# A change to a kernel

A Trainium2 kernel in raw Bass. Each change is traced through the code before it is run; then its result is given, and at the end why.

## The inputs

The reference program's inputs, by name, type and shape:

~~~text
L0_attn_x: float32 [2, 1024, 512]
L0_attn_wq: float32 [512, 512]
L0_attn_wk: float32 [512, 512]
L0_attn_wv: float32 [512, 512]
L0_attn_wo: float32 [512, 512]
L0_ffn_W_base: float32 [512, 512]
L0_ffn_b_base: float32 [512]
L0_ffn_W_router: float32 [8, 512]
L0_ffn_A_stack: float32 [8, 16, 512]
L0_ffn_B_stack: float32 [8, 512, 16]
~~~

## The kernel

This version passes the check below. Parts that the changes do not touch are left out, as marked.

~~~python
from contextlib import ExitStack
import numpy as np
import concourse.bass as bass
from concourse import mybir
F32 = mybir.dt.float32
F32R = mybir.dt.float32r
BF16 = mybir.dt.bfloat16
U32 = mybir.dt.uint32
ACT = mybir.ActivationFunctionType
ALU = mybir.AluOpType
AX = mybir.AxisListType
P = 128
B, S, D = 2, 1024, 512
H, HD = 32, 16
E, R = 8, 16
ER = E * R
KT = D // P
CHUNK = 512
CHUNKS = S // CHUNK
TPC = CHUNK // P
NCH = B * CHUNKS
QH = 4
NG = H // QH
ROUNDS = B * NG
GW = QH * HD
TT = S // P
PARTS = 3
SLOTS = 6
KROWS = SLOTS * HD
MROWS = KROWS + 2
THETA = 10000.0
EPS = 1e-5
SCALE = float(HD) ** -0.5
LORA_SCALE = 32.0 / R
MASKED = -1e30
RING = 3
FLIGHT = 2
PC = 4
TILES = B * TT
K_WEIGHTS, V_WEIGHTS = 1, 3
STATS_AT = 0
WEIGHT_TURNS = KT + 3
STAGED = 16 * (4 + KT)
def max_tasks():
    tasks = []
    for i in [*range(TPC, TT), *range(TPC)]:
        width = (i + 1) * P
        for part, w in enumerate([min(width, CHUNK)] + ([width - CHUNK] if width > CHUNK else [])):
            per = min(QH, CHUNK // w)
            per = 1 if per == 3 else per
            for h in range(0, QH, per):
                tasks.append((i, part, h, per, w))
    return tasks
def preln_block(nc, x, wq, wk, wv, wo, w_base, b_base, w_router, a_stack, b_stack, cos_t, sin_t, consts, out):
    tasks = max_tasks()
    NT = len(tasks)
    units = [(1, j) for j in range(TT)] + [(0, j) for j in range(TPC)]
    NU = len(units)
    assert NU % RING == 0 and NT % 2 == 0 and ROUNDS % RING == 1
    last_of = {1: TT - 1, 0: TPC - 1}
    width = [CHUNK - max(0, j - c * TPC) * P for c, j in units]
    pieces_of_work = [(u, k) for u in range(1, NU) for k in range(3)]
    spans = [width[u] if k < 2 else width[u - 1] for u, k in pieces_of_work]
    LATE = sum(t[0] >= TPC for t in tasks)
    FIRST = 2
    extras, given = {"begin": [*range(FIRST)]}, FIRST
    for k, piece in enumerate(pieces_of_work):
        upto = max(given, NT * sum(spans[:k + 1]) // sum(spans))
        here = []
        for f in range(given, upto):
            here.append(f)
            if f == LATE + 2:
                here.append("M1")
        if piece == (3, 2):
            here.append("R")
        given = upto
        extras[piece] = here
    extras["end"] = ["M0"]
    order = [e for here in extras.values() for e in here]
    turn_of = {e: k for k, e in enumerate(e for e in order if e != "R")}
    TURNS = len(turn_of)
    FIRST_TURNS = NT + 2
    BANKS = 3
    between = [("V", t) for t in range(TPC)] + [("W", g) for g in range(KT)]
    late_turns = [("W", g) for g in range(KT, WEIGHT_TURNS)]
    for f in range(NT):
        between.append(f)
        if f % 4 == 3 and late_turns:
            between.append(late_turns.pop(0))
        if f == LATE + 2:
            between.append("M1")
    between.append("M0")
    assert not late_turns
    ring_order = [e for e in between if not isinstance(e, tuple)]
    assert given == NT and RING % BANKS == 0
    with ExitStack() as ctx:
        def sb(name, shape, dt=F32):
            return ctx.enter_context(nc.sbuf_tensor(name, shape, dt))
        def sem(name):
            return ctx.enter_context(nc.semaphore(name))
        v_all = sb("v_all", [P, TT, ROUNDS * GW])
# ... lines 102 to 104 left out
        mask_k = sb("mask_k", [P, P], BF16)
        wo_hl = sb("wo_hl", [P, 2, KT, D], F32R)
        wb_hl = sb("wb_hl", [P, 2, KT, D], F32R)
        ar_hl = sb("ar_hl", [P, 2, KT, ER + E], F32R)
# ... lines 109 to 117 left out
        KB = 256
        def slicer(tensor):
            return lambda at, n: tensor[:, int(at * KB):int((at + n) * KB)]
        with ExitStack() as stage:
            def own(name, shape, dt=F32):
                return stage.enter_context(nc.sbuf_tensor(name, shape, dt))
            w_hl = own("w_hl", [P, 2, 3, KT, D], F32R)
            xT_hl = own("xT_hl", [P, 2, 2, KT, CHUNK], F32R)
            region = slicer(own("arena1", [P, 44 * KB]))
        xin = region(0, 8).rearrange("p (t d) -> p t d", t=TPC)
# ... lines 128 to 132 left out
        with ExitStack() as stage:
            region = slicer(stage.enter_context(nc.sbuf_tensor("arena2", [P, 124 * KB], F32)))
# ... lines 135 to 140 left out
        att = region(92, 32).rearrange("p (k n) -> p k n", k=KT * B)
        wo_st = region(8, 8).rearrange("p (k n) -> p k n", k=KT)
        a_st = region(32, 2)
        b_st = region(34, 2).rearrange("p (o e r) -> p o e r", o=KT, e=E)
        r_st = region(36, 2)[0:E]
        with ExitStack() as stage:
            stage.enter_context(nc.sbuf_tensor("last_slot", [P, 8 * KB], F32))
            at_hl = stage.enter_context(nc.sbuf_tensor("at_hl", [P, FLIGHT, 2, KT, P], F32R))
            xnT_hl = stage.enter_context(nc.sbuf_tensor("xnT_hl", [P, FLIGHT, 2, KT, P], F32R))
            hT_hl = stage.enter_context(nc.sbuf_tensor("hT_hl", [P, FLIGHT, 2, P], F32R))
            region = slicer(stage.enter_context(nc.sbuf_tensor("arena3", [P, 17 * KB], F32)))
# ... lines 152 to 154 left out
        ps = ctx.enter_context(nc.psum_tensor("ps", [P, 8, 512], F32))
        outs = nc.dram_tensor("outs", [ROUNDS, QH, 2 * HD, S], F32).ap()
        recs = nc.dram_tensor("recs", [ROUNDS, QH, S], F32).ap()
        pieces = nc.dram_tensor("pieces", [2, PARTS, ROUNDS, QH, HD, S], BF16).ap()
# ... lines 159 to 174 left out
        comb1 = small[:, 240:272].rearrange("p (u n) -> p u n", u=4)
        consts_loaded, staged_wb, staged = sem("consts_loaded"), sem("staged_wb"), sem("staged")
        weights_loaded = [sem(f"weights_loaded{w}") for w in range(3)]
        wh_ready, wl_ready, wl_ready_pool = sem("wh_ready"), sem("wl_ready"), sem("wl_ready_pool")
        xh_ready, wth_ready, tr_high = sem("xh_ready"), sem("wth_ready"), sem("tr_high")
        tables_loaded = [sem(f"tables_loaded{c}") for c in range(CHUNKS)]
        x_loaded = sem("x_loaded")
# ... lines 182 to 186 left out
        dve_step = sem("dve_step")
        tp_ready, xT_ready = sem("tp_ready"), sem("xT_ready")
        qk_ready, qf_ready = sem("qk_ready"), sem("qf_ready")
        v_ready, v_copied = sem("v_ready"), sem("v_copied")
        t1_ready, ro_ready, p1_ready, r1_ready, p2_ready, p3_ready = (
# ... lines 192 to 212 left out
        TP, QK = (0, 1), (2, 3, 4, 5)
        def v_bank(k, t):
            return 2 if k == NCH - 1 and t == TPC - 1 else (7, 6)[t % 2]
        KS_BANK, RING_BANK, O_BANK = 0, 4, 7
        BASE, WO_BANK, XT_BANK, HT_BANK, AR_BANK = 0, 2, 4, 5, 6
        MAXIMA_DONE = BANKS + FIRST_TURNS + (ROUNDS - 1) * TURNS
        PV_DONE = RING + ROUNDS * NU
        PERIOD = 2 * RING
        LOOPED = (ROUNDS - 1 - RING) // PERIOD * PERIOD
        assert LOOPED == 2 * PERIOD
        def tile_of(n):
            return n % NG // 2 * B + n // NG
        def looped_tile(i, u):
            return i * (tile_of(PERIOD + u) - tile_of(u)) + tile_of(u)
        def turn(n, e):
            if isinstance(n, int) and n == -1:
                return ring_order.index(e)
            return n * TURNS + (FIRST_TURNS + turn_of[e])
        def ring_bank(n, s, e):
            if isinstance(n, int):
                return RING_BANK + turn(n, e) % BANKS
            return RING_BANK + (FIRST_TURNS + s * TURNS + turn_of[e]) % BANKS
        def all_steps(eng, step, after={}):
            for t in range(FLIGHT):
                step(t, t)
                if t in after:
                    after[t]()
            with eng.Fori(0, (TILES - 2 * FLIGHT) // FLIGHT) as i:
                for u in range(FLIGHT):
                    step(i * FLIGHT + FLIGHT + u, u)
            for t in range(TILES - FLIGHT, TILES + 2):
                step(t, t % FLIGHT)
        def has(t, ahead):
            return not isinstance(t, int) or 0 <= t + ahead < TILES
        def att_tile(t):
            return att.rearrange("p (k b) n -> p k (b n)", b=B)[:, :, bass.ds(t * P, P)]
        def weight_turn(g):
            bank = ps[:, TP[g % 2]]
            if g < KT:
                return wb_hl[:, :, g], bank
            if g == KT:
                return ar_hl[:, :, :, 0:ER], bank.rearrange("p (k n) -> p k n", k=KT)
            if g == KT + 1:
                return ar_hl[:, :, :, ER:ER + E], bank[:, 0:KT * E].rearrange("p (k n) -> p k n", k=KT)
            return bt_hl[:], bank
        def alone(eng):
            eng.sem_inc(carried, 1)
# ... lines 260 to 262 left out
        def _(sp):
# ... lines 264 to 276 left out
            def load_round(n, s):
                for qk, dst, use in ((0, qs, (0, 0, 0, 1, 1, 2)), (1, ks, (0, 1, 2, 0, 1, 0))):
                    for slot, part in enumerate(use):
                        src = pieces[qk, part].rearrange("n h d t -> d n h t")[:, bass.ds(n, 1)].rearrange("d n h t -> d (n h) t")
                        if qk == 0:
                            src = src.rearrange("d h (c t) -> d c h t", c=CHUNKS)
                        sp.dma_start(dst[HD * slot:HD * (slot + 1), s], src).then_inc(stack_loaded[s], 16)
            def next_x(k):
                if k <= NCH:
                    sp.wait_ge(tp_ready, TPC * k)
                if k < NCH:
                    sp.dma_start(xin, xrows[k]).then_inc(x_loaded, 16)
                elif k == NCH:
                    sp.dma_start(wb_st, w_base.rearrange("(o p) n -> p o n", p=P)).then_inc(staged_wb, 16)
            next_x(1)
            for k in range(NCH):
                b, c = k // CHUNKS, k % CHUNKS
                for m in range(2 * KT):
                    t = 2 * KT * k + m
                    if k == NCH - 1 and m == 2 * KT - 2:
                        sp.wait_ge(qk_ready, NCH * 2 * KT)
                        load_round(0, 0)
                    sp.wait_ge(p3_ready, 2 + t + 1)
# ... lines 300 to 302 left out
                next_x(k + 2)
            sp.dma_start(a_st, a_stack.rearrange("e r n -> (e r) n")).then_inc(staged, 16)
            sp.dma_start(r_st, w_router).then_inc(staged, 16)
            for o in range(KT):
                sp.dma_start(b_st[:, o], b_stack[:, o * P:(o + 1) * P, :].rearrange("e p r -> p e r")).then_inc(staged, 16)
            sp.dma_start(wo_st, wo.rearrange("(k p) n -> p k n", p=P)).then_inc(staged, 16)
            sp.dma_start(bias[:], b_base.partition_broadcast(P)).then_inc(staged, 16)
            def load_rows(n, s, c):
                sp.wait_ge(bank_emptied, BANKS + turn(n - 1, ("M0", "M1")[c]) + 1)
                for a in range(2):
                    sp.dma_start(qs[KROWS + a:KROWS + a + 1, s, c].rearrange("p h (i t) -> p (h i) t", t=P),
                                 mrow[0:QH * TPC, c, a, :]).then_inc(rows_loaded[c], 16)
            def store_outputs(n, cc):
                sp.wait_ge(o_copied, 2 * n + cc + 2)
                alone(sp)
                c = CHUNKS - 1 - cc
                dst = outs[bass.ds(n, 1), :, :, c * CHUNK:(c + 1) * CHUNK].rearrange("n h r q -> (n h r) q")
                sp.dma_start(dst, ot[:, cc]).then_inc(ot_stored[cc], 16)
            def load_outputs(n, tile, half):
                sp.wait_ge(divided, n + 1)
                alone(sp)
                for cc in range(CHUNKS):
                    sp.wait_ge(ot_stored[cc], 16 * (n + 2))
                alone(sp)
                src = outs[bass.ds(n, 1)]
                dst = att[half * GW:(half + 1) * GW, bass.ds(tile, 1)].rearrange("p o n -> p (o n)")
                sp.dma_start(dst, src[:, :, 0:HD].rearrange("n h d q -> (n h) d q")).then_inc(att_loaded[half], 16)
                sp.wait_ge(rec_ready, n + 1)
                alone(sp)
                sp.dma_start(rc[:], src[:, :, HD].rearrange("n h (x w) -> (n h) x w", x=P // QH)).then_inc(dens_loaded, 16)
            def spread_reciprocals(n, half):
                sp.wait_ge(rec_ready, n + 2)
                alone(sp)
                flat = recs[bass.ds(n, 1)].rearrange("n h q -> (n h) q")
                sp.dma_start(flat.rearrange("h (x w) -> h x w", x=P // QH), rc[:]).then_inc(rec_stored, 16)
                sp.wait_ge(rec_stored, 16 * (n + 1))
                alone(sp)
                src = flat.unsqueeze(1).broadcast_to([QH, HD, S])
                sp.dma_start(rcb[half * GW:(half + 1) * GW], src).then_inc(rcb_loaded[half], 16)
            def sp_round(n, u, tile, load=True):
                load_rows(n + 1, (u + 1) % RING, 1)
                store_outputs(n, 0)
                load_rows(n + 1, (u + 1) % RING, 0)
                store_outputs(n, 1)
                load_outputs(n, tile, u % 2)
                if load:
                    sp.wait_ge(pv_done, RING + NU * (n + 1))
                    load_round(n + RING, u % RING)
                spread_reciprocals(n, u % 2)
            for s in range(PC):
                sp.wait_ge(stored[s], 16 * (1 + NCH * 2 * KT // PC))
            sp.wait_ge(v_copied, 2 + TPC * NCH)
            sp.wait_ge(wt_copied, WEIGHT_TURNS)
            sp.wait_ge(wo_low, 1)
            load_round(1, 1)
# ... lines 358 to 384 left out
        def _(pool):
            nc.gpsimd.memset(mhalf, -0.5).then_inc(half_ready, 1)
            pool.sem_inc(p3_ready, 2)
            nc.gpsimd.memset(rc[:], 1.0).then_inc(dens_loaded, 16)
            pool.sem_inc(divided, 2)
            pool.wait_ge(half_ready, 1)
            def low_weights(w):
                pool.wait_ge(wh_ready, w + 1)
                nc.gpsimd.tensor_tensor(w_hl[:, 1, w], w_raw[:, w], w_hl[:, 0, w].bitcast(F32), ALU.subtract).then_inc(
                    wl_ready_pool, 1)
            def rstd_of(k):
                pool.wait_ge(aggr_done, k + 1)
                nc.gpsimd.tensor_scalar(veps, mv[:, :, 1], EPS, 1.0, ALU.add, ALU.mult).then_inc(eps_added, 1)
                pool.wait_ge(eps_added, k + 1)
                nc.gpsimd.tensor_tensor(rstd, veps, mhalf, ALU.pow).then_inc(rstd_ready, 1)
            rstd_of(0)
            for k in range(NCH):
                c = k % CHUNKS
                if k + 1 < NCH:
                    rstd_of(k + 1)
                pool.wait_ge(tables_loaded[c], 32)
                for m in range(2 * KT + 2):
                    t = k * 2 * KT + m
                    if m < 2 * KT:
                        pool.wait_ge(qf_ready, t + 1)
                        pool.wait_ge(r1_ready, t + 1)
                        nc.gpsimd.tensor_tensor(ro[:, m % 2], qf[:, m % 2], cs[:, 0, c * CHUNK:(c + 1) * CHUNK],
                                                ALU.mult).then_inc(t1_ready, 1)
                    if m >= 2:
                        pool.wait_ge(p2_ready, t - 1)
                        v = (m - 2) % PC
                        nc.gpsimd.tensor_tensor(pc[:, v, 2], r1[:, m % 2], pc[:, v, 1], ALU.subtract).then_inc(p3_ready, 1)
                    if k == 0 and m in (K_WEIGHTS, V_WEIGHTS):
                        low_weights(1 if m == K_WEIGHTS else 2)
            pool.wait_ge(qk_ready, NCH * 2 * KT)
            pool.wait_ge(p3_ready, 2 + NCH * 2 * KT)
            nc.gpsimd.memset(ks[KROWS:MROWS, 0], 1.0).then_inc(ones_set, 1)
            pool.wait_ge(ones_set, 1)
            pool.wait_ge(wth_ready, 2)
            nc.gpsimd.tensor_tensor(wo_hl[:, 1], wo_st, wo_hl[:, 0].bitcast(F32), ALU.subtract).then_inc(wo_low, 1)
            pool.wait_ge(wt_copied, KT)
            pool.wait_ge(v_copied, 2 + TPC * NCH)
            nc.gpsimd.memset(vs[:, :, :, :, HD:2 * HD], 1.0).then_inc(ones_set, 1)
            def gather_v(n, s):
                src = v_all[:, :, bass.ds(n * GW, GW)].rearrange("p j (h d) -> p j h d", h=QH)
                nc.gpsimd.tensor_copy(vs[:, s, :, :, 0:HD], src).then_inc(vs_ready, 1)
            def divide(n, tile, half):
                pool.wait_ge(att_loaded[half], (n - half) * 8 + 16)
                pool.wait_ge(rcb_loaded[half], (n - half) * 8 + 16)
                pool.wait_ge(divided, n + 2)
                rows = slice(half * GW, (half + 1) * GW)
                a = att[rows, bass.ds(tile, 1)].rearrange("p o n -> p (o n)")
                nc.gpsimd.tensor_tensor(a, a, rcb[rows], ALU.mult).then_inc(divided, 1)
            def pool_round(n, u, tile, gather=True):
                if gather:
                    pool.wait_ge(pv_done, RING + NU * (n + 1))
                    pool.wait_ge(divided, n + 2)
                    gather_v(n + RING, u % RING)
                pool.wait_ge(vs_ready, n + RING + 1 if gather else ROUNDS)
                divide(n, tile, u % 2)
            for n in range(RING):
                gather_v(n, n)
            pool.wait_ge(vs_ready, RING)
            pool.wait_ge(wt_copied, WEIGHT_TURNS)
            nc.gpsimd.memset(ks[KROWS:MROWS, 1:RING], 1.0).then_inc(ones_set, 1)
            pool.wait_ge(ones_set, 3)
# ... lines 451 to 455 left out
            def divide_last():
                pool.wait_ge(x1b_ready, FLIGHT + FLIGHT)
                divide(ROUNDS - 1, tile_of(ROUNDS - 1), (ROUNDS - 1) % 2)
                pool.wait_ge(divided, 2 + ROUNDS)
                pool.sem_inc(tiles_there, TT)
            def low_att(t, u):
                pool.wait_ge(ath_ready, t + 1)
                nc.gpsimd.tensor_tensor(at_hl[:, u, 1], att_tile(t), at_hl[:, u, 0].bitcast(F32), ALU.subtract).then_inc(
                    atl_ready, 1)
            def pool_step(t, u):
                if has(t, 1):
                    low_att(t + 1, (u + 1) % FLIGHT)
                if has(t, 0):
                    pool.wait_ge(aggr3, t + 1)
                    alone(pool)
                    nc.gpsimd.tensor_scalar(veps[:, u:u + 1], mv[:, u, 1:2], EPS, 1.0, ALU.add, ALU.mult).then_inc(eps3, 1)
                    pool.wait_ge(eps3, t + 1)
                    nc.gpsimd.tensor_tensor(rstd[:, u:u + 1], veps[:, u:u + 1], mhalf[:, 0:1], ALU.pow).then_inc(rstd3, 1)
                    pool.wait_ge(y_read, t + 1)
                    nc.gpsimd.tensor_tensor(x1b[:, u], x1[:, u], bias[:], ALU.add).then_inc(x1b_ready, 1)
# ... lines 476 to 481 left out
        def _(act):
            act.sem_inc(v_copied, 2)
            def high_weights(w):
                act.wait_ge(weights_loaded[w], 16)
                nc.scalar.copy(w_hl[:, 0, w], w_raw[:, w]).then_inc(wh_ready, 1)
            def high_x(k, t):
                act.wait_ge(tp_ready, k * TPC + t + 1)
                nc.scalar.copy(xT_hl[:, k % 2, 0, :, t * P:(t + 1) * P],
                               ps[:, TP[t % 2]].rearrange("p (k n) -> p k n", k=KT)).then_inc(xh_ready, 1)
            def copy_v(k, t):
                act.wait_ge(v_ready, k * TPC + t + 1)
                nc.scalar.copy(v_all[:, k % CHUNKS * TPC + t, k // CHUNKS * D:(k // CHUNKS + 1) * D], ps[:, v_bank(k, t)]).then_inc(
                    v_copied, 1)
            high_weights(0)
            for t in range(TPC):
                high_x(0, t)
            for k in range(NCH):
                for m in range(2 * KT + 2):
                    t = k * 2 * KT + m
                    if m < 2 * KT:
                        act.wait_ge(qk_ready, t + 1)
                        nc.scalar.copy(qf[:, m % 2], ps[:, QK[m % 4]]).then_inc(qf_ready, 1)
                    if 1 <= m <= 2 * KT:
                        v = (m - 1) % PC
                        act.wait_ge(ro_ready, t)
                        act.wait_ge(stored[v], 16 + 16 * (k * (2 * KT // PC) + (m - 1) // PC))
                        nc.scalar.copy(pc[:, v, 0], ro[:, (m - 1) % 2]).then_inc(p1_ready, 1)
                    if m >= 2:
                        act.wait_ge(r1_ready, t + 1)
                        nc.scalar.copy(pc[:, (m - 2) % PC, 1], r1[:, m % 2]).then_inc(p2_ready, 1)
                    if k == 0 and m in (K_WEIGHTS, V_WEIGHTS):
                        high_weights(1 if m == K_WEIGHTS else 2)
                if k + 1 < NCH:
                    copy_v(k, 0)
                    copy_v(k, 1)
                    high_x(k + 1, 0)
                    high_x(k + 1, 1)
                    copy_v(k, 2)
                    high_x(k + 1, 2)
                    high_x(k + 1, 3)
                    copy_v(k, 3)
            for e in between:
                if e in range(NT) or e in ("M1", "M0"):
                    continue
                kind, g = e
                if kind == "V":
                    copy_v(NCH - 1, g)
                else:
                    act.wait_ge(wt_ready, g + 1)
                    dst, src = weight_turn(g)
                    nc.scalar.copy(dst[:, 0], src).then_inc(wth_ready, 1)
                if e == ("W", 0):
                    act.wait_ge(staged, STAGED)
                    nc.scalar.copy(wo_hl[:, 0], wo_st).then_inc(wth_ready, 1)
            def exps(n, u, slot):
                c, j = units[u]
                w = CHUNK - max(0, j - c * TPC) * P
                for hp in range(2):
                    act.wait_ge(k_scores, 2 * NU * n + 2 * u + hp + 1)
                    if hp == 0:
                        act.wait_ge(pv_done, NU * n + u + 1)
                    nc.scalar.activation(pr[:, slot, 2 * hp:2 * hp + 2, 0:w], ps[:, KS_BANK + 2 * hp:KS_BANK + 2 * hp + 2, 0:w],
                                         ACT.Exp, scale=SCALE).then_inc(exp_done, 1)
            def copy_output(n, cc, done):
                act.wait_ge(pv_done, RING + NU * n + done)
                act.wait_ge(ot_stored[cc], 16 * (n + 1))
                nc.scalar.copy(ot[:, cc], ps[:, O_BANK]).then_inc(o_copied, 1)
            def act_round(n):
                for u in range(1, NU):
                    exps(n, u, u % RING)
                    if u == TT:
                        copy_output(n, 0, TT)
                if not (isinstance(n, int) and n == ROUNDS - 1):
                    exps(n + 1, 0, 0)
                copy_output(n, 1, NU)
            def high_att(t, u):
                act.wait_ge(tiles_there, t + 1)
                nc.scalar.copy(at_hl[:, u, 0], att_tile(t)).then_inc(ath_ready, 1)
            act.sem_inc(exp_done, 2)
            act.sem_inc(o_copied, 1)
            exps(0, 0, 0)
            with act.Fori(0, (ROUNDS - 1) // RING) as i:
                for u in range(RING):
                    act_round(i * RING + u)
            act_round(ROUNDS - 1)
            def act_step(t, u):
                w = (u + 1) % FLIGHT
                if has(t, 1):
                    if not (isinstance(t, int) and t == 0):
                        act.wait_ge(wo_ready, t)
                    high_att(t + 1, w)
                if has(t, -2):
                    act.wait_ge(hT_ready, t - 1)
                    nc.scalar.copy(hT_hl[:, u, 0], ps[:, HT_BANK, 0:P]).then_inc(hh_ready, 1)
                if has(t, -1):
                    act.wait_ge(gap_ready, t)
                    nc.scalar.activation(ex[:, w:w + 1], gap[:, w:w + 1], ACT.Exp).then_inc(ex_ready, 1)
                if has(t, 0):
                    act.wait_ge(xnT_ready, t + 1)
                    nc.scalar.copy(xnT_hl[:, u, 0], ps[:, XT_BANK].rearrange("p (k n) -> p k n", k=KT)).then_inc(xnh_ready, 1)
            high_att(0, 0)
            all_steps(act, act_step)
        @block.vector
        def _(dve):
            steps = [0]
            def link(ins, base):
                steps[0] += 1
                ins.then_inc(dve_step, 1)
                dve.wait_ge(dve_step, base + steps[0])
            dve.sem_inc(r1_ready, 2)
            swap = [l ^ 1 for l in range(32)]
            def moments_of(k):
                dve.wait_ge(x_loaded, 16 * (k + 1))
                for t in range(TPC):
                    nc.vector.bn_stats(stats[:, t], xin[:, t]).then_inc(stats_done, 1)
                for t in range(TPC):
                    dve.wait_ge(stats_done, k * TPC + t + 1)
                    last = nc.vector.bn_aggr(mv[:, t], stats[:, t])
                last.then_inc(aggr_done, 1)
            def normal_of(k):
                dve.wait_ge(rstd_ready, k + 1)
                for t in range(TPC):
                    nc.vector.tensor_scalar(xin[:, t], xin[:, t], mv[:, t, 0:1], rstd[:, t:t + 1],
                                            ALU.subtract, ALU.mult).then_inc(xn_ready, 1)
            def low_x(k):
                for t in range(TPC):
                    dve.wait_ge(xh_ready, k * TPC + t + 1)
                    cols = slice(t * P, (t + 1) * P)
                    nc.vector.tensor_tensor(xT_hl[:, k % 2, 1, :, cols], ps[:, TP[t % 2]].rearrange("p (k n) -> p k n", k=KT),
                                            xT_hl[:, k % 2, 0, :, cols].bitcast(F32), ALU.subtract).then_inc(xT_ready, 1)
            moments_of(0)
            dve.wait_ge(consts_loaded, 16)
            nc.vector.tensor_copy(ident_b[:], ident)
            nc.vector.tensor_copy(mask_q[:], cst[:, P:2 * P])
            nc.vector.tensor_copy(mask_k[:], cst[:, 2 * P:3 * P]).then_inc(consts_ready, 1)
            normal_of(0)
            dve.wait_ge(wh_ready, 1)
            nc.vector.tensor_tensor(w_hl[:, 1, 0], w_raw[:, 0], w_hl[:, 0, 0].bitcast(F32), ALU.subtract).then_inc(wl_ready, 1)
            low_x(0)
            for k in range(NCH):
                c = k % CHUNKS
                if k + 1 < NCH:
                    moments_of(k + 1)
                dve.wait_ge(tables_loaded[c], 32)
                for m in range(2 * KT + 1):
                    t = k * 2 * KT + m
                    s = m % 2
                    if m < 2 * KT:
                        dve.wait_ge(qf_ready, t + 1)
                        link(nc.vector.stream_shuffle(sw[:, s], qf[:, s], swap), 0)
                        link(nc.vector.tensor_tensor(sw[:, s], sw[:, s], cs[:, 1, c * CHUNK:(c + 1) * CHUNK], ALU.mult), 0)
                        dve.wait_ge(t1_ready, t + 1)
                        nc.vector.tensor_tensor(ro[:, s], ro[:, s], sw[:, s], ALU.add).then_inc(ro_ready, 1)
                    if m >= 1:
                        v = (m - 1) % 2
                        dve.wait_ge(p1_ready, t)
                        dve.wait_ge(p3_ready, t)
                        nc.vector.tensor_tensor(r1[:, v], ro[:, v], pc[:, (m - 1) % PC, 0], ALU.subtract).then_inc(r1_ready, 1)
                    if k + 1 < NCH and m == STATS_AT:
                        normal_of(k + 1)
                if k + 1 < NCH:
                    low_x(k + 1)
            base2 = steps[0]
            steps[0] = 0
            dve.sem_inc(bank_emptied, BANKS)
            def maximum(n, s, e):
                i, part, h, per, w = tasks[e]
                dve.wait_ge(bank_filled, turn(n, e) + 1)
                src = ps[:, ring_bank(n, s, e), 0:per * w].rearrange("p (h n) -> p h n", h=per)
                if i < TPC:
                    nc.vector.tensor_reduce(nm[:, 0, h:h + per, i], src, AX.X, ALU.max, negate=True).then_inc(bank_emptied, 1)
                else:
                    nc.vector.tensor_reduce(mxp[:, h:h + per, i - TPC, part], src, AX.X, ALU.max).then_inc(bank_emptied, 1)
                    if e == LATE - 1:
                        dve.wait_ge(bank_emptied, BANKS + turn(n, e) + 1)
                        nc.vector.tensor_reduce(nm[:, 1], mxp[:], AX.X, ALU.max, negate=True).then_inc(nm_ready, 1)
            def split_rows(n, s, e, m):
                c = ("M0", "M1").index(e)
                dve.wait_ge(bank_filled, turn(n, e) + 1)
                if not (isinstance(m, int) and m == 0):
                    dve.wait_ge(rows_loaded[c], m * 32)
                rows = ps[0:QH * TPC, ring_bank(n, s, e), 0:P]
                nc.vector.tensor_copy(mrow[0:QH * TPC, c, 0], rows).then_inc(m1_ready, 1)
                dve.wait_ge(m1_ready, 2 * m + 2 - c)
                nc.vector.tensor_tensor(mrow[0:QH * TPC, c, 1], rows, mrow[0:QH * TPC, c, 0], ALU.subtract).then_inc(
                    bank_emptied, 1)
            def reciprocals(n):
                dve.wait_ge(dens_loaded, 16 * (n + 2))
                alone(dve)
                nc.vector.reciprocal(rc[:], rc[:]).then_inc(rec_ready, 1)
            for e in between:
                if e in ("M1", "M0"):
                    split_rows(-1, -1, e, 0)
                elif e in range(NT):
                    maximum(-1, -1, e)
                elif e[0] == "W":
                    g = e[1]
                    dve.wait_ge(wth_ready, g + 1 + (g > 0))
                    dst, src = weight_turn(g)
                    nc.vector.tensor_tensor(dst[:, 1], src, dst[:, 0].bitcast(F32), ALU.subtract).then_inc(wt_copied, 1)
            with dve.Fori(0, (ROUNDS - 1) // RING) as i:
                for u in range(RING):
                    n = i * RING + u
                    for e in order:
                        if e in ("M1", "M0"):
                            split_rows(n, u, e, n + 1)
                        elif e == "R":
                            reciprocals(n - 1)
                        else:
                            maximum(n, u, e)
            dve.sem_inc(x1_ready, FLIGHT)
            dve.sem_inc(h_ready, FLIGHT)
            dve.sem_inc(y_read, FLIGHT)
            reciprocals(ROUNDS - 2)
            dve.wait_ge(xr_loaded, 16)
            dve.wait_ge(staged, STAGED)
            def moments(t, u, base):
                dve.wait_ge(x1b_ready, t + 1)
                dve.wait_ge(wo_ready, t + 1)
                nc.vector.tensor_tensor(x1[:, u], ps[:, WO_BANK + u], residual(t), ALU.add).then_inc(x1_ready, 1)
                dve.wait_ge(x1_ready, FLIGHT + t + 1)
                link(nc.vector.bn_stats(stats[:, u], x1[:, u]), base)
                alone(dve)
                nc.vector.bn_aggr(mv[:, u], stats[:, u]).then_inc(aggr3, 1)
            def residual(t):
                return xrf[:, t * D:(t + 1) * D] if isinstance(t, int) else xrf[:, bass.ds(t * D, D)]
            def top_two(t, u, base):
                dve.wait_ge(ar_ready, t + 1)
                link(nc.vector.tensor_copy(lg[:, u], ps[:, AR_BANK + u, ER:ER + E]), base)
                alone(dve)
                link(nc.vector.max(top[:, u], lg[:, u]), base)
                nc.vector.tensor_tensor(gap[:, u:u + 1], top[:, u, 1:2], top[:, u, 0:1], ALU.subtract).then_inc(gap_ready, 1)
                link(nc.vector.max_index(topi[:, u], top[:, u], lg[:, u]), base)
                link(nc.vector.tensor_copy(idxf[:, u], topi[:, u, 0:2]), base)
            def weigh(t, u, base):
                dve.wait_ge(ex_ready, t + 1)
                link(nc.vector.tensor_scalar(den[:, u:u + 1], ex[:, u:u + 1], 1.0, 1.0 / LORA_SCALE, ALU.add, ALU.mult), base)
                link(nc.vector.reciprocal(w0[:, u:u + 1], den[:, u:u + 1]), base)
                link(nc.vector.tensor_tensor(w1[:, u:u + 1], w0[:, u:u + 1], ex[:, u:u + 1], ALU.mult), base)
                link(nc.vector.tensor_scalar(comb0[:, u], iota, idxf[:, u, 0:1], w0[:, u:u + 1], ALU.is_equal, ALU.mult), base)
                link(nc.vector.tensor_scalar(comb1[:, u], iota, idxf[:, u, 1:2], w1[:, u:u + 1], ALU.is_equal, ALU.mult), base)
                link(nc.vector.tensor_tensor(comb[:, u], comb0[:, u], comb1[:, u], ALU.add), base)
                nc.vector.tensor_tensor(h3[:, u].rearrange("p (e r) -> p e r", e=E),
                                        ps[:, AR_BANK + u, 0:ER].rearrange("p (e r) -> p e r", e=E),
                                        comb[:, u].unsqueeze(2).broadcast_to([P, E, R]), ALU.mult).then_inc(h_ready, 1)
            LINKS = (1, 3 + 1, 6)
            def dve_step_of(t, u):
                w = (u + 1) % FLIGHT
                steps[0] = 0
                first = isinstance(t, int) and t == 0
                base = base2 if first else t * sum(LINKS) + (base2 + LINKS[0] - sum(LINKS))
                if has(t, 0):
                    moments(t, u, base)
                if has(t, -2):
                    dve.wait_ge(hh_ready, t - 1)
                    nc.vector.tensor_tensor(hT_hl[:, u, 1], ps[:, HT_BANK, 0:P], hT_hl[:, u, 0].bitcast(F32), ALU.subtract).then_inc(
                        hl_ready, 1)
                if has(t, -1):
                    top_two(t - 1, w, base)
                if has(t, 0):
                    dve.wait_ge(rstd3, t + 1)
                    nc.vector.tensor_scalar(xn[:, u], x1[:, u], mv[:, u, 0:1], rstd[:, u:u + 1],
                                            ALU.subtract, ALU.mult).then_inc(xn3, 1)
                if has(t, -1):
                    weigh(t - 1, w, base)
# ... lines 747 to 751 left out
                if has(t, 0):
                    dve.wait_ge(xnh_ready, t + 1)
                    nc.vector.tensor_tensor(xnT_hl[:, u, 1], ps[:, XT_BANK].rearrange("p (k n) -> p k n", k=KT),
                                            xnT_hl[:, u, 0].bitcast(F32), ALU.subtract).then_inc(xnl_ready, 1)
            def stored_before(t, u):
                return (t - u) * (16 // FLIGHT)
            all_steps(dve, dve_step_of, {0: lambda: reciprocals(ROUNDS - 1)})
        @block.tensor
        def _(pe):
            mm, tr = nc.tensor.matmul, nc.tensor.transpose
            pe.wait_ge(consts_loaded, 16)
            def three_products(out_ap, stationary, moving, first, last_of_group):
                for p, (a, b) in enumerate(((0, 0), (0, 1), (1, 0))):
                    done = mm(out_ap, stationary(a), moving(b), start=first and p == 0, stop=last_of_group and p == 2)
                return done
            def transpose_x(k, t):
                pe.wait_ge(xn_ready, k * TPC + t + 1)
                if k * TPC + t >= 2:
                    pe.wait_ge(xT_ready, k * TPC + t - 1)
                for kt in range(KT):
                    last = tr(ps[:, TP[t % 2], kt * P:(kt + 1) * P], xin[:, t, kt * P:(kt + 1) * P], ident)
                last.then_inc(tp_ready, 1)
            def project_v(k, t):
                pe.wait_ge(v_copied, k * TPC + t + 1)
                for kt in range(KT):
                    last = three_products(ps[:, v_bank(k, t)], lambda a: xT_hl[:, k % 2, a, kt, t * P:(t + 1) * P],
                                          lambda a: w_hl[:, a, 2, kt], kt == 0, kt == KT - 1)
                last.then_inc(v_ready, 1)
            for t in range(TPC):
                transpose_x(0, t)
            for k in range(NCH):
                pe.wait_ge(xT_ready, k * TPC + TPC)
                for m in range(2 * KT):
                    if k == 0 and m == 0:
                        pe.wait_ge(wl_ready, 1)
                    if k == 0 and m == KT:
                        pe.wait_ge(wl_ready_pool, 1)
                    if k > 0 or m >= 4:
                        pe.wait_ge(qf_ready, k * 2 * KT + m - 3)
                    for kt in range(KT):
                        last = three_products(ps[:, QK[m % 4]],
                                              lambda a: w_hl[:, a, m // KT, kt, (m % KT) * P:(m % KT + 1) * P],
                                              lambda a: xT_hl[:, k % 2, a, kt], kt == 0, kt == KT - 1)
                    last.then_inc(qk_ready, 1)
                if k == 0:
                    pe.wait_ge(wl_ready_pool, 2)
                if k + 1 < NCH:
                    project_v(k, 0)
                    project_v(k, 1)
                    transpose_x(k + 1, 0)
                    transpose_x(k + 1, 1)
                    project_v(k, 2)
                    transpose_x(k + 1, 2)
                    transpose_x(k + 1, 3)
                    project_v(k, 3)
            def transpose_weights(g):
                if g == 0:
                    pe.wait_ge(staged_wb, 16)
                if g == KT:
                    pe.wait_ge(staged, STAGED)
                if g >= 2:
                    pe.wait_ge(wt_copied, g - 1)
                bank = ps[:, TP[g % 2]]
                for o in range(KT):
                    if g < KT:
                        last = tr(bank[:, o * P:(o + 1) * P], wb_st[:, o, g * P:(g + 1) * P], ident)
                    elif g == KT:
                        last = tr(bank[:, o * P:(o + 1) * P], a_st[:, o * P:(o + 1) * P], ident)
                    elif g == KT + 1:
                        last = tr(bank[:, o * E:(o + 1) * E], r_st[:, o * P:(o + 1) * P], cst[0:E, 0:E])
                    else:
                        last = tr(bank[:, o * P:(o + 1) * P], b_st[:, o].rearrange("p e r -> p (e r)"), ident)
                last.then_inc(wt_ready, 1)
# ... lines 825 to 846 left out
            def times_v(n, s, u):
                c, j = units[u]
                q0 = max(0, j - c * TPC) * P
                pe.wait_ge(exp_done, 2 + 2 * NU * n + 2 * u + 2)
                if u == 0:
                    pe.wait_ge(vs_ready, n + 1)
                if j == 0:
                    pe.wait_ge(o_copied, 2 * n + (u > 0) + 1)
                for h in range(QH):
                    last = mm(ps[2 * HD * h:2 * HD * (h + 1), O_BANK, q0:CHUNK], vs[:, s, j, h], pr[:, u % RING, h, 0:CHUNK - q0],
                              start=j == 0, stop=j == last_of[c])
                last.then_inc(pv_done, 1)
            def key_scores(n, s, u, hp):
                c, j = units[u]
                q0 = CHUNK - width[u]
                pe.wait_ge(exp_done, 2 * NU * n + 2 * u + hp + 1)
                for h in (2 * hp, 2 * hp + 1):
                    diagonal = j >= c * TPC
                    o = ps[:, KS_BANK + h]
                    last = mm(o[:, 0:width[u]], ks[0:MROWS, s, h, j * P:(j + 1) * P], qs[0:MROWS, s, c, h, q0:CHUNK],
                              start=True, stop=not diagonal)
                    if diagonal:
                        last = mm(o[:, 0:P], ident_b[:], mask_k[:], start=False, stop=True)
                last.then_inc(k_scores, 1)
            def first_scores(n, s):
                pe.wait_ge(rows_loaded[1], 32 * n + 32)
                for hp in range(2):
                    key_scores(n, s, 0, hp)
            def pe_round(n, s, following=True):
# ... lines 876 to 881 left out
                for u in range(1, NU):
                    if u == TT:
                        pe.wait_ge(rows_loaded[0], 32 * n + 32)
                    for k in range(3):
# ... lines 886 to 889 left out
                        for e in extras[u, k]:
                            if following and e != "R":
                                extra(n, s, e)
                if following:
# ... lines 894 to 898 left out
            pe.sem_inc(pv_done, RING)
            for e in between:
                if e in range(NT) or e in ("M1", "M0"):
                    if e == 0:
                        pe.wait_ge(stack_loaded[0], 16 * 2 * SLOTS)
                        pe.wait_ge(qf_ready, NCH * 2 * KT)
                        pe.wait_ge(v_copied, NCH * TPC)
                    extra(-1, -1, e)
                elif e[0] == "V":
                    project_v(NCH - 1, e[1])
                else:
                    transpose_weights(e[1])
            pe.wait_ge(ones_set, 1)
            pe.wait_ge(wt_copied, WEIGHT_TURNS)
            pe.wait_ge(v_copied, 2 + NCH * TPC)
            first_scores(0, 0)
            with pe.Fori(0, (ROUNDS - 1) // RING) as i:
# ... lines 916 to 919 left out
            def pe_step(t, u):
                w = (u + 1) % FLIGHT
                if isinstance(t, int) and t == 1:
                    pe.wait_ge(o_copied, 1 + 2 * ROUNDS)
                if has(t, 0):
                    pe.wait_ge(atl_ready, t + 1)
                    pe.wait_ge(x1_ready, t + 1)
                    for kt in range(KT):
                        last = three_products(ps[:, WO_BANK + u], lambda a: at_hl[:, u, a, kt], lambda a: wo_hl[:, a, kt],
                                              kt == 0, kt == KT - 1)
                    last.then_inc(wo_ready, 1)
# ... lines 931 to 953 left out
_INS = ['L0_attn_x', 'L0_attn_wq', 'L0_attn_wk', 'L0_attn_wv', 'L0_attn_wo', 'L0_ffn_W_base', 'L0_ffn_b_base',
        'L0_ffn_W_router', 'L0_ffn_A_stack', 'L0_ffn_B_stack']
def _shape_constants():
# ... lines 957 to 967 left out
    consts[:, 3 * P:] = np.arange(E)
    return {"cos_t": cos_t, "sin_t": sin_t, "consts": consts}
def kernel(**inputs):
    import concourse.bacc as bacc
    from concourse.bass_utils import run_bass_kernel_spmd
    nc = bacc.Bacc("TRN2", target_bir_lowering=False, num_devices=1)
    arrays = {f"in_{name}": np.ascontiguousarray(inputs[name]) for name in _INS}
    arrays.update(_shape_constants())
    args = [nc.dram_tensor(n, a.shape, mybir.dt.from_np(a.dtype), kind="ExternalInput").ap() for n, a in arrays.items()]
    args.append(nc.dram_tensor("out", (B, S, D), F32, kind="ExternalOutput").ap())
    preln_block(nc, *args)
    r = run_bass_kernel_spmd(nc, [arrays], core_ids=[0])
    return r.results[0]["out"]
~~~

## The check

Each version is built for the chip and then run in the instruction-level simulator with its race detector on. The run must end, and the outputs must be finite and agree with the reference within bounds. A version can fail by a data race, a semaphore race, a deadlock, NaN or inf, wrong values, a read of memory that it has not written, or a refusal by the build. The simulator fills memory that was never written with NaN and refuses most reads of bytes that still belong to an earlier tile.

## Change 1, to the kernel above

~~~diff
--- before.py
+++ after.py
@@ -38,7 +38,6 @@
 PC = 4
 TILES = B * TT
 K_WEIGHTS, V_WEIGHTS = 1, 3
-STATS_AT = 0
 WEIGHT_TURNS = KT + 3
 STAGED = 16 * (4 + KT)
 def max_tasks():
@@ -81,7 +80,15 @@
     TURNS = len(turn_of)
     FIRST_TURNS = NT + 2
     BANKS = 3
-    between = [("V", t) for t in range(TPC)] + [("W", g) for g in range(KT)]
+    def plan(k):
+        if k == 0:
+            return [("QK", 0), ("moments", 0), ("QK", 1), ("QK", 2), ("normal", 0), ("QK", 3), ("QK", 4), ("QK", 5), ("V", 0), ("QK", 6),
+                    ("V", 1), ("QK", 7), ("T", 0), ("T", 1), ("V", 2), ("T", 2), ("T", 3), ("V", 3)]
+        if k == NCH - 1:
+            return [("QK", 0), ("QK", 1), ("V", 0), ("QK", 2), ("QK", 3), ("V", 1), ("QK", 4), ("QK", 5), ("QK", 6), ("QK", 7)]
+        return [("QK", 0), ("QK", 1), ("V", 0), ("moments", 0), ("QK", 2), ("QK", 3), ("normal", 0), ("V", 1), ("QK", 4), ("QK", 5), ("T", 0), ("T", 1),
+                ("V", 2), ("QK", 6), ("QK", 7), ("T", 2), ("T", 3), ("V", 3)]
+    between = [("V", t) for t in range(TPC // 2, TPC)] + [("W", g) for g in range(KT)]
     late_turns = [("W", g) for g in range(KT, WEIGHT_TURNS)]
     for f in range(NT):
         between.append(f)
@@ -400,10 +407,12 @@
             rstd_of(0)
             for k in range(NCH):
                 c = k % CHUNKS
-                if k + 1 < NCH:
-                    rstd_of(k + 1)
                 pool.wait_ge(tables_loaded[c], 32)
-                for m in range(2 * KT + 2):
+                for kind, m in plan(k) + [("QK", 2 * KT), ("QK", 2 * KT + 1)]:
+                    if kind == "moments":
+                        rstd_of(k + 1)
+                    if kind != "QK":
+                        continue
                     t = k * 2 * KT + m
                     if m < 2 * KT:
                         pool.wait_ge(qf_ready, t + 1)
@@ -420,7 +429,7 @@
             pool.wait_ge(p3_ready, 2 + NCH * 2 * KT)
             nc.gpsimd.memset(ks[KROWS:MROWS, 0], 1.0).then_inc(ones_set, 1)
             pool.wait_ge(ones_set, 1)
-            pool.wait_ge(wth_ready, 2)
+            pool.wait_ge(wth_ready, WEIGHT_TURNS + 1)
             nc.gpsimd.tensor_tensor(wo_hl[:, 1], wo_st, wo_hl[:, 0].bitcast(F32), ALU.subtract).then_inc(wo_low, 1)
             pool.wait_ge(wt_copied, KT)
             pool.wait_ge(v_copied, 2 + TPC * NCH)
@@ -496,7 +505,13 @@
             for t in range(TPC):
                 high_x(0, t)
             for k in range(NCH):
-                for m in range(2 * KT + 2):
+                for kind, m in plan(k) + [("QK", 2 * KT), ("QK", 2 * KT + 1)]:
+                    if kind == "V":
+                        copy_v(k, m)
+                    if kind == "T":
+                        high_x(k + 1, m)
+                    if kind != "QK":
+                        continue
                     t = k * 2 * KT + m
                     if m < 2 * KT:
                         act.wait_ge(qk_ready, t + 1)
@@ -511,15 +526,6 @@
                         nc.scalar.copy(pc[:, (m - 2) % PC, 1], r1[:, m % 2]).then_inc(p2_ready, 1)
                     if k == 0 and m in (K_WEIGHTS, V_WEIGHTS):
                         high_weights(1 if m == K_WEIGHTS else 2)
-                if k + 1 < NCH:
-                    copy_v(k, 0)
-                    copy_v(k, 1)
-                    high_x(k + 1, 0)
-                    high_x(k + 1, 1)
-                    copy_v(k, 2)
-                    high_x(k + 1, 2)
-                    high_x(k + 1, 3)
-                    copy_v(k, 3)
             for e in between:
                 if e in range(NT) or e in ("M1", "M0"):
                     continue
@@ -530,9 +536,7 @@
                     act.wait_ge(wt_ready, g + 1)
                     dst, src = weight_turn(g)
                     nc.scalar.copy(dst[:, 0], src).then_inc(wth_ready, 1)
-                if e == ("W", 0):
-                    act.wait_ge(staged, STAGED)
-                    nc.scalar.copy(wo_hl[:, 0], wo_st).then_inc(wth_ready, 1)
+            nc.scalar.copy(wo_hl[:, 0], wo_st).then_inc(wth_ready, 1)
             def exps(n, u, slot):
                 c, j = units[u]
                 w = CHUNK - max(0, j - c * TPC) * P
@@ -603,12 +607,11 @@
                 for t in range(TPC):
                     nc.vector.tensor_scalar(xin[:, t], xin[:, t], mv[:, t, 0:1], rstd[:, t:t + 1],
                                             ALU.subtract, ALU.mult).then_inc(xn_ready, 1)
-            def low_x(k):
-                for t in range(TPC):
-                    dve.wait_ge(xh_ready, k * TPC + t + 1)
-                    cols = slice(t * P, (t + 1) * P)
-                    nc.vector.tensor_tensor(xT_hl[:, k % 2, 1, :, cols], ps[:, TP[t % 2]].rearrange("p (k n) -> p k n", k=KT),
-                                            xT_hl[:, k % 2, 0, :, cols].bitcast(F32), ALU.subtract).then_inc(xT_ready, 1)
+            def low_x(k, t):
+                dve.wait_ge(xh_ready, k * TPC + t + 1)
+                cols = slice(t * P, (t + 1) * P)
+                nc.vector.tensor_tensor(xT_hl[:, k % 2, 1, :, cols], ps[:, TP[t % 2]].rearrange("p (k n) -> p k n", k=KT),
+                                        xT_hl[:, k % 2, 0, :, cols].bitcast(F32), ALU.subtract).then_inc(xT_ready, 1)
             moments_of(0)
             dve.wait_ge(consts_loaded, 16)
             nc.vector.tensor_copy(ident_b[:], ident)
@@ -617,13 +620,20 @@
             normal_of(0)
             dve.wait_ge(wh_ready, 1)
             nc.vector.tensor_tensor(w_hl[:, 1, 0], w_raw[:, 0], w_hl[:, 0, 0].bitcast(F32), ALU.subtract).then_inc(wl_ready, 1)
-            low_x(0)
+            for t in range(TPC):
+                low_x(0, t)
             for k in range(NCH):
                 c = k % CHUNKS
-                if k + 1 < NCH:
-                    moments_of(k + 1)
                 dve.wait_ge(tables_loaded[c], 32)
-                for m in range(2 * KT + 1):
+                for kind, m in plan(k) + [("QK", 2 * KT)]:
+                    if kind == "moments":
+                        moments_of(k + 1)
+                    if kind == "normal":
+                        normal_of(k + 1)
+                    if kind == "T":
+                        low_x(k + 1, m)
+                    if kind != "QK":
+                        continue
                     t = k * 2 * KT + m
                     s = m % 2
                     if m < 2 * KT:
@@ -637,10 +647,6 @@
                         dve.wait_ge(p1_ready, t)
                         dve.wait_ge(p3_ready, t)
                         nc.vector.tensor_tensor(r1[:, v], ro[:, v], pc[:, (m - 1) % PC, 0], ALU.subtract).then_inc(r1_ready, 1)
-                    if k + 1 < NCH and m == STATS_AT:
-                        normal_of(k + 1)
-                if k + 1 < NCH:
-                    low_x(k + 1)
             base2 = steps[0]
             steps[0] = 0
             dve.sem_inc(bank_emptied, BANKS)
@@ -676,7 +682,7 @@
                     maximum(-1, -1, e)
                 elif e[0] == "W":
                     g = e[1]
-                    dve.wait_ge(wth_ready, g + 1 + (g > 0))
+                    dve.wait_ge(wth_ready, g + 1)
                     dst, src = weight_turn(g)
                     nc.vector.tensor_tensor(dst[:, 1], src, dst[:, 0].bitcast(F32), ALU.subtract).then_inc(wt_copied, 1)
             with dve.Fori(0, (ROUNDS - 1) // RING) as i:
@@ -773,6 +779,8 @@
                 last.then_inc(tp_ready, 1)
             def project_v(k, t):
                 pe.wait_ge(v_copied, k * TPC + t + 1)
+                if v_bank(k, t) in QK:
+                    pe.wait_ge(qf_ready, k * 2 * KT + KT + 1)
                 for kt in range(KT):
                     last = three_products(ps[:, v_bank(k, t)], lambda a: xT_hl[:, k % 2, a, kt, t * P:(t + 1) * P],
                                           lambda a: w_hl[:, a, 2, kt], kt == 0, kt == KT - 1)
@@ -781,7 +789,15 @@
                 transpose_x(0, t)
             for k in range(NCH):
                 pe.wait_ge(xT_ready, k * TPC + TPC)
-                for m in range(2 * KT):
+                for kind, m in plan(k):
+                    if kind == "V":
+                        if (k, m) == (0, 0):
+                            pe.wait_ge(wl_ready_pool, 2)
+                        project_v(k, m)
+                    if kind == "T":
+                        transpose_x(k + 1, m)
+                    if kind != "QK":
+                        continue
                     if k == 0 and m == 0:
                         pe.wait_ge(wl_ready, 1)
                     if k == 0 and m == KT:
@@ -793,17 +809,6 @@
                                               lambda a: w_hl[:, a, m // KT, kt, (m % KT) * P:(m % KT + 1) * P],
                                               lambda a: xT_hl[:, k % 2, a, kt], kt == 0, kt == KT - 1)
                     last.then_inc(qk_ready, 1)
-                if k == 0:
-                    pe.wait_ge(wl_ready_pool, 2)
-                if k + 1 < NCH:
-                    project_v(k, 0)
-                    project_v(k, 1)
-                    transpose_x(k + 1, 0)
-                    transpose_x(k + 1, 1)
-                    project_v(k, 2)
-                    transpose_x(k + 1, 2)
-                    transpose_x(k + 1, 3)
-                    project_v(k, 3)
             def transpose_weights(g):
                 if g == 0:
                     pe.wait_ge(staged_wb, 16)
~~~

### Trace

1. Hunks in order.
 - `STATS_AT` goes.
 - `plan(k)` is added: an order of QK, V, T, moments and normal items per chunk. `between` keeps only V2 and V3 of the last chunk.
 - Pool: `rstd_of(k + 1)` moves to the "moments" place. The wait before `wo_hl[:, 1]` becomes `wth_ready >= WEIGHT_TURNS + 1`.
 - ACT: `copy_v` and `high_x` follow the plan. The `wo_hl[:, 0]` copy moves behind the `between` loop and loses its `staged` wait.
 - DVE: `low_x(k, t)` is per tile. moments, normal and low_x follow the plan. The weight wait becomes `g + 1`.
 - PE: `project_v` gains a `qf_ready` wait for a bank in QK. V and T items are interleaved with QK, and `wl_ready_pool >= 2` moves before V(0,0).
 - Touched: `xin`, `mv`, `rstd`, `xT_hl`, `v_all`, `wo_hl`, PSUM banks 0 to 7.

2. Does each plan hold every item once? plan(0) has QK 0..7, V0..3, T0..3, one moments and one normal. plan(1) and plan(2) have the same set. plan(3) has QK 0..7, V0 and V1; V2 and V3 come from `range(TPC // 2, TPC)`. V counts reach 16, so `v_copied` ends at 2 + 16 = 18, which Pool and PE wait for. T runs for chunks 1, 2, 3 plus the initial four: `tp_ready` ends at 16. The counts agree.

3. Can QK and V collide in PSUM? QK uses banks 2 to 5. V uses 7 and 6, and (3,3) uses bank 2. `project_v(k, t)` waits `v_copied >= 4k + t + 1`; two are preset, so 4k + t - 1 copies are complete, tile t - 2 included, which is the previous user of that bank. V(1,0) waits for 5: copies through (0,2), bank 7. V(1,1) waits for 6: through (0,3), bank 6. V(3,3) adds `qf_ready >= 24 + 4 + 1 = 29`, thus index 28 (chunk 3, m = 4), the last writer of bank 2, has been read. Closed.

4. Ring banks are 4, 5 and 6. Could V(3,1) in bank 6 still be unread? Before task 0, PE waits `v_copied >= 16`, meaning 14 copies, the last being (3,1); and `qf_ready >= 32` covers banks 4 and 5. V2 sits in bank 7, which is no ring bank. Bank 2 returns as a key-score bank only after `v_copied >= 18`.

5. T banks 0 and 1: `transpose_x(k, t)` waits `xT_ready >= 4k + t - 1`, so low_x of tile t - 2 has read the bank. For T(1,2) that is 5, the low_x of (1,0). DVE reads after `xh_ready`, so ACT's read precedes DVE's and they do not meet. The first weight turns reuse 0 and 1 after PE's `xT_ready >= 16` before chunk 3. No conflict.

6. Are `xT_hl` halves overwritten early? T items of plan(1) fill half 0, last read by chunk 0, whose final item V3 precedes plan(1) on PE. The Trainium skill's tensor-engine page says MATMULs start and complete in program order, so the `tp_ready` that ACT waits for implies those reads ended. DVE follows through `xh_ready`. The same holds for chunk 3 over half 1.

7. `xin`: `next_x(k)` waits `tp_ready >= 4k` before loading. moments_of(1) needs `x_loaded >= 32`, from `next_x(1)` after the first four transposes. moments_of(2), in plan(1), needs 48 from `next_x(2)`, issued by SP after chunk 0's p3 results and `tp_ready >= 8`. Pool produces the last p3 at m = 9, behind plan(0) and before plan(1). moments_of(3) likewise waits on chunk 1. No backward wait.

8. `mv` and `rstd`: Pool's rstd_of(k+1) waits `aggr_done >= k + 2`, which DVE issues after normal_of(k) on its FIFO queue; normal_of(k+1) waits `rstd_ready >= k + 2`. So Pool does not overwrite `rstd` before the previous normal has read it.

9. Does the new order form a cycle? In plan(1):
 - PE QK m waits for qf m - 4.
 - ACT QK m waits for PE m, and for ro and r1 of DVE m - 1.
 - Pool m waits for ACT m (p2, qf) and DVE m - 1.
 - DVE m waits for Pool m (t1), ACT m (p1) and Pool m - 1 (p3).
 - T(2): PE needs DVE's low_x of T(0), which sits after DVE's QK5; QK5 needs only items no later than QK5.
 - T(0) needs xn, from normal behind QK3.
 - Pool's moments wait needs DVE's moments at the same place.
 
 Every edge points to an earlier place, or at one place along PE, ACT, Pool, DVE, except moments, where DVE precedes Pool and DVE there waits only for SP. There is no cycle.

10. First chunk weights: PE QK4 waits `wl_ready_pool >= 1`, from Pool at m = 1. V(0,0), behind QK5, waits for 2, from Pool at m = 3, which needs ACT `high_weights(2)` at m = 3. All come before QK5 can finish its consumers. Closed.

11. Buffer `qf[:, m % 2]`: ACT writes index t after waiting at step m - 1 for `ro_ready >= t - 1`, so index t - 2 was consumed by Pool's product and DVE's shuffle. At m = 0 of a new chunk the trailing steps 8 and 9 have run, since they stand behind the plan. The interleaved V and T items touch neither qf nor ro.

12. The `staged` wait removed on ACT: does the wo copy read `wo_st` unwritten? WEIGHT_TURNS is 7. ACT has waited `wt_ready >= 7`; PE at `g == KT` waited `staged >= STAGED` before its transpose. So PE's wait precedes `wt_ready` 5, and all staged loads, wo included, have landed. ACT reads after that. Then `wth_ready` becomes 8, which Pool awaits, so both `wo_st` and `wo_hl[:, 0]` are complete.

13. The `wth_ready` numbering: turn g now posts g + 1; DVE waits `g + 1`. Only ACT increments it, in order. Correct.

14. Does Pool's later wait deadlock? Turns 4, 5 and 6 come after tasks 3, 7 and 11 in `between`; NT is 38 (27 late tasks plus 11), so all get placed. Those tasks need `stack_loaded[0]` from `load_round(0, 0)` and DVE's `bank_emptied`. Pool sets `ks[KROWS:MROWS, 0]` before the wait. PE asks for `ones_set` only after the loop. `split_rows` with m = 0 skips `rows_loaded`. SP needs `wo_low` only after issuing the staged loads. The body of `extra` is left out; no printed line makes it wait for Pool's later work.

15. Is `wo_st` (arena2, 8 to 16 KiB) overwritten while now read later? SP waits `wo_low` before `load_round(1, 1)`. Pool's own vs gathers and ks memset of slots 1 and 2 follow in its order on the same partitions. Other layouts are left out. Pool's read was not ordered before the `between` tasks earlier either, and no new writer appears.

16. Operands: ACT copies and DVE subtractions keep their former forms; Pool still touches only SBUF. `plan` is defined before the blocks, and each loop uses `continue` before computing t. `link` counts keep their number, so `base2` is unchanged.

17. Weighing: no fault is met. The riskiest new access is the unguarded `nc.scalar.copy(wo_hl[:, 0], wo_st)`, closed by PE's `pe.wait_ge(staged, STAGED)` at `g == KT` through `wt_ready`; next is V(3,3) in bank 2, closed by the `qf_ready` wait. Left-out lines carry a small remaining risk. The forecast is a pass.

Verdict before the run: it passes the check (chance of passing: 86 in 100).

### Result

The version passed the check.

## Why change 1 passed

A near version failed with a data race:

~~~text
PsumBankConflict: PSUM bank conflict (core 0): PE WRITE(ps) and the earlier Activation READ(ps) both use PSUM bank 2, partitions 0-31, and nothing orders them: the earlier instruction is Activation instruction #115 and engine PE is only synchronized with Activation instructions through #114.
Prior Instruction I-1784 : ACT TensorCopy wait:S[qk_ready]>=29 out=[dt.float32@arena1_set+4096:[[11264, 128], [1, 512]]] in=[dt.float32@ps_set+1024:[[4096, 128], [1, 512]]]  update:S[qf_ready]++1
[cut]
~~~

From that version to this one:

~~~diff
--- before.py
+++ after.py
@@ -780,4 +780,6 @@
             def project_v(k, t):
                 pe.wait_ge(v_copied, k * TPC + t + 1)
+                if v_bank(k, t) in QK:
+                    pe.wait_ge(qf_ready, k * 2 * KT + KT + 1)
                 for kt in range(KT):
                     last = three_products(ps[:, v_bank(k, t)], lambda a: xT_hl[:, k % 2, a, kt, t * P:(t + 1) * P],
~~~

The weakest place is `project_v(3, 3)`, because `v_bank` puts that tile in bank 2, which is also `QK[0]`. The last QK user of bank 2 is m = 4 of chunk 3, index 28, read by ACT's `nc.scalar.copy(qf[:, m % 2], ps[:, QK[m % 4]])`.

In the kernel before the change, `v_copied >= 16` protected it: 14 copies, through (3,1), and ACT issued that copy after all its QK reads. `plan(NCH - 1)` now places V1 before QK4, so the same wait covers ACT only through (3,1). PE's QK7 waits `qf_ready >= 28`, index 27. Index 28 stayed uncovered.

The near version's message matches. The ACT read waits `qk_ready>=29`, 24 + 4 + 1. Counting ACT's instructions from the code gives 103 before chunk 3, copy (3,1) as #114 and the m = 4 copy as #115. The two added lines wait `qf_ready >= 29`, exactly that read.

The deciding rule, from the PSUM skill page and the message, is that two engines touching one bank and quadrant must be ordered. The page measures a collision as a hardware error with wrong data; the near version on a chip is not run.

The trace in hindsight. The forecast was right. Step 3 decided it: `qf_ready >= 24 + 4 + 1 = 29` names index 28 as "the last writer of bank 2", and the near version failed on exactly that read. The recounts hold: 18 for `v_copied`, 27 + 11 = 38 tasks, `wth_ready` 8, and `wt_ready` 5 for `g == KT`.

Step 3 does not say why the old wait stopped sufficing, and step 17 ranks the `wo_st` copy above bank 2. Step 14 rested on the left-out body of `extra`, and step 15 on left-out layouts. The passing run leaves neither doubt open in the simulator for this program; a chip is not run. Step 15 also leans on Pool's own order for the memset of `ks[KROWS:MROWS, 1:RING]`, whose operand starts at partition 96; the GPSIMD skill page does not take that order as a barrier between the Q7 cores, and what orders this memset is `pool.wait_ge(vs_ready, RING)`.

To carry over. When copies that release a PSUM bank move ahead of other reads on the same engine, recount what each surviving semaphore wait still covers, down to the last read of every bank that two uses share.
